# A change to a kernel

A Trainium2 kernel in raw Bass. Each change is traced through the code before it is run; then its result is given, and at the end why.

## The inputs

From the reference program:

~~~python
kernel_name = 'mk_seq_postln_d1_jaxref_r4_af8b33'
~~~

The reference program's inputs, by name, type and shape:

~~~text
L0_attn_x: float32 [8, 1024, 256]
L0_attn_Wq1: float32 [256, 256]
L0_attn_Wq2: float32 [256, 256]
L0_attn_Wk1: float32 [256, 256]
L0_attn_Wk2: float32 [256, 256]
L0_attn_Wv: float32 [512, 256]
L0_attn_Wc: float32 [256, 512]
L0_attn_gn_w: float32 [32]
L0_attn_gn_b: float32 [32]
L0_attn_gamma: float32 [32]
L0_attn_lq1: float32 [16, 1, 1]
L0_attn_lk1: float32 [16, 1, 1]
L0_attn_lq2: float32 [16, 1, 1]
L0_attn_lk2: float32 [16, 1, 1]
L0_ffn_wqkv: float32 [2, 256, 1536]
L0_ffn_q_scale: float32 [2, 64]
L0_ffn_k_scale: float32 [2, 64]
L0_ffn_wo: float32 [2, 512, 256]
L0_ffn_ln_g: float32 [2, 256]
L0_ffn_ln_b: float32 [2, 256]
L0_ffn_w1: float32 [2, 256, 1364]
L0_ffn_b1: float32 [2, 1364]
L0_ffn_w2: float32 [2, 682, 256]
L0_ffn_b2: float32 [2, 256]
~~~

## The kernel

This version passes the check below. Parts that the changes do not touch are left out, as marked.

~~~python
import math
from contextlib import ExitStack
import concourse.bass as bass
from concourse import mybir
F32 = mybir.dt.float32
BF16 = mybir.dt.bfloat16
ALU = mybir.AluOpType
ACT = mybir.ActivationFunctionType
AX_X = mybir.AxisListType.X
P = 128
EPS = 1e-5
NEG = -3.0e38
START = 64
HEADS = 16
HS = 16
VC = 2 * HS
LAMBDA_INIT = 0.8 - 0.6 * math.exp(-0.3 * (12 - 1))
SCALE = 1.0 / math.sqrt(HS)
Q_PARTS = (0, 0, 0, 1, 1, 2)
K_PARTS = (0, 1, 2, 0, 1, 0)
KDIM = HS * len(Q_PARTS)
KALL = KDIM + 2
UNROLL = 4
# ... lines 24 to 28 left out
HB = 6
HP = -(-HID // HB)
NORM_SHIFT = 10
def done(n):
    return n + START
def sent(n):
    return 16 * n + START
def max_pieces():
    out = []
    for r in range(8):
        for c0 in range(0, (r + 1) * P, 512):
            c1 = min(c0 + 512, (r + 1) * P)
            out.append((r, c0, c1 - c0, c1 == (r + 1) * P))
    return out
def halves(kb):
    out = []
    for half in range(2):
        lo, hi = max(kb * P, half * 512), (half + 1) * 512
        if lo < hi:
            out.append((half, lo, hi))
# ... lines 49 to 54 stand in the diff
        top = [nc.sbuf_base]
        def sb(name, shape, dt):
            n = 2 if dt == BF16 else 4
            for x in shape[1:]:
                n *= x
            at = (top[0] + 31) // 32 * 32
            top[0] = at + n
            return nc.alloc_sbuf_tensor_at(name, shape, dt, offset=at)
# ... lines 63 to 67 left out
        ps = ctx.enter_context(nc.psum_tensor("ps", [P, 8, 512], F32))
        psb = ps[:, :, :].bitcast(BF16)
        ones = sb("ones", [P, VC], F32)
# ... lines 71 to 77 left out
        causal = sb("causal", [P, 512], F32)
# ... lines 79 to 83 left out
        lam_in = sb("lam_in", [P, 4, HEADS], F32)
        lam_t = sb("lam_t", [P, 2, HEADS], F32)
        nlam = sb("nlam", [P, HEADS, VC], F32)
# ... lines 87 to 89 left out
        qt = sb("qt", [P, UNROLL, 2, 1024], BF16)
        kt = sb("kt", [P, UNROLL, 2, 1024], BF16)
        va = sb("va", [P, 8, 512], F32)
        vs = sb("vs", [P, 2, 8, 2, VC], F32)
        pt = sb("pt", [P, 2, 2, 1024], F32)
        junk = sb("junk", [P, 2, 512], BF16)
        mc = sb("mc", [P, 2, 2, 8], F32)
        mm = sb("mm", [P, 2, 8], F32)
        nm = sb("nm", [P, 2, 2, 8], BF16)
        mt = sb("mt", [32, P], BF16)
        ev = sb("ev", [P, 1024], F32)
# ... lines 101 to 142 left out
        hh = sb("hh", [HP, 2, HB, 512], F32)
# ... lines 144 to 156 left out
        op_ready = [sem(f"op_ready{u}") for u in range(UNROLL)]
        max_full = sem("max_full")
        max_free = sem("max_free")
        mc_done = sem("mc_done")
        mx_done = sem("mx_done")
        nm_done = sem("nm_done")
        mrow_ready = sem("mrow_ready")
        st_full = sem("st_full")
        exp_done = sem("exp_done")
        masked = sem("masked")
        vs_ready = sem("vs_ready")
        pv_done = sem("pv_done")
        ev_done = sem("ev_done")
        ln_done = sem("ln_done")
        rb_done = sem("rb_done")
        wy_done = sem("wy_done")
# ... lines 173 to 243 left out
        dve_passed = sem("dve_passed")
        pool_passed = sem("pool_passed")
# ... lines 246 to 249 left out
        def _(sp):
            sp.dma_start(wqk[:], d["wqk"]).then_inc(w_ready, 16)
            sp.dma_start(wv[:], d["wv"]).then_inc(w_ready, 16)
            sp.dma_start(lam_in[:], d["lam"]).then_inc(w_ready, 16)
            sp.dma_start(gnp[:], d["gnp"]).then_inc(w_ready, 16)
            sp.dma_start(identf[:], d["identf"]).then_inc(w_ready, 16)
            sp.dma_start(wc[:], d["wc"]).then_inc(w_ready, 16)
            with sp.Fori(0, nb) as b:
                sp.wait_ge(z_done, done(b * 4))
                sp.dma_start(xt[:], d["x"][bass.ds(b, 1)].rearrange("a c p t -> p (a c) t")).then_inc(x_ready, 16)
# ... lines 260 to 272 stand in the diff
                def values_out(h):
                    sp.wait_ge(wy_done, done(b * 16 + h + 1))
                    if h == 0:
                        sp.wait_ge(norm_done, done(b * 2))
                        sp.wait_ge(stored, sent(b * 2))
# ... lines 278 to 289 stand in the diff
                        values_out(h - 1)
                values_out(HEADS - 1)
                for half in range(2):
                    sp.wait_ge(norm_done, done(b * 2 + half + 1))
                    sp.dma_start(d["sx"][bass.ds(b, 1), :, :, half * 512:half * 512 + 512].rearrange("a c p t -> p (a c) t"),
                                 z[:, :, half * 512:half * 512 + 512]).then_inc(stored, 16)
            sp.wait_ge(stored, sent(nb * 2))
            with sp.Fori(0, LAYERS) as l:
                sp.wait_ge(storedb, sent(l * (nb * 2)))
                for t, name in ((wqkv, "wqkv"), (tabc, "tabc"), (scl, "scl"), (wo, "wo"), (w1, "w1"), (w2, "w2"),
                                (lnp, "lnp"), (b1, "b1"), (b2, "b2")):
                    src = d[name] if name == "tabc" else d[name][bass.ds(l, 1)].rearrange("a p n -> p (a n)")
# ... lines 302 to 304 left out
                    sp.dma_start(t[:], src).then_inc(wl_ready, 16)
                def load(b):
                    lb = l * nb + b
                    sp.wait_ge(xs_ready, done(lb))
                    sp.dma_start(xin[:], d["sx"][bass.ds(lb, 1)].rearrange("a c p t -> p (a c) t")).then_inc(xin_ready, 16)
                def store(b):
                    lb = l * nb + b
                    for half in range(2):
                        sp.wait_ge(xo_done, done(lb * 4 + 2 * half + 2))
                        sp.dma_start(d["sx"][bass.ds(lb + nb, 1), :, :, half * 512:half * 512 + 512].rearrange("a c p t -> p (a c) t"),
                                     xo[:, :, half * 512:half * 512 + 512]).then_inc(storedb, 16)
                load(0)
                with sp.Fori(0, nb - 1) as b:
# ... lines 318 to 320 left out
            sp.wait_ge(storedb, sent(LAYERS * nb * 2))
            with sp.Fori(0, nb) as b:
                sp.wait_ge(storedc, sent(b * 2))
                sp.dma_start(zc[:], d["sx"][bass.ds(b + LAYERS * nb, 1)].rearrange("a c p t -> p (a c) t")).then_inc(z_ready, 16)
                sp.dma_start(xin[:], d["sx"][bass.ds(b, 1)].rearrange("a c p t -> p (a c) t")).then_inc(z_ready, 16)
                for half in range(2):
                    sp.wait_ge(norm_done, done(nb * 2 + b * 2 + half + 1))
                    sp.dma_start(d["out"][bass.ds(b, 1), :, :, half * 512:half * 512 + 512].rearrange("a c p t -> p (a c) t"),
                                 zc[:, :, half * 512:half * 512 + 512]).then_inc(storedc, 16)
            sp.wait_ge(storedc, sent(nb * 2))
        @block.tensor
        def _(pe):
            pe.wait_ge(w_ready, sent(N_W))
            pe.wait_ge(const_ready, done(8))
            pe.wait_ge(ident_ready, done(1))
            def feature_norm(k, src, ready):
                for half in range(2):
                    ready(half)
                    for c in range(2):
                        mmi = pe.matmul(ps[:, 4 + half, :], mean_w[:], src[:, c, half * 512:half * 512 + 512],
                                        start=c == 0, stop=c == 1)
                    mmi.then_inc(mean_full, 1)
                for half in range(2):
                    pe.wait_ge(sq_done, done(k * 2 + half + 1))
                    for c in range(2):
                        mmi = pe.matmul(ps[:, 6 + half, :], mean_w[:], sq[:, c, :], start=c == 0, stop=c == 1)
                    mmi.then_inc(var_full, 1)
            with pe.Fori(0, nb) as b:
                h0 = pe.snap(b * HEADS)
                pe.wait_ge(x_ready, sent(b + 1))
                pe.wait_ge(norm_done, done(b * 2))
                for s in range(QKV_SLOTS):
# ... lines 353 to 358 left out
                            pe.wait_ge(rest_done, done(b * 16 + (o if o < 8 else o - 8) + 1))
                    for kc in range(2):
                        if 8 <= s < 16:
                            blk = s - 8
                            mmi = pe.matmul(ps[:, s % 4, :], xt[:, kc, blk * P:(blk + 1) * P], wv[:, kc, :],
                                            start=kc == 0, stop=kc == 1)
                        else:
                            c, n, half = k // 8, k % 8 // 2, k % 2
# ... lines 367 to 385 stand in the diff
                        pe.wait_ge(mrow_ready, sent(2 * g + 2))
                    pe.wait_ge(exp_done, done(g * 16 + 2 * kb + i - 1))
                    for half, lo, hi in halves(kb):
                        mmi = pe.matmul(ps[:, 2 * i + half, lo - half * 512:hi - half * 512],
# ... lines 390 to 436 stand in the diff
                    for f in range(4):
                        mmi = pe.matmul(ps[:, n, :], wc[:, f, oc * P:(oc + 1) * P], ya[:, f, half * 512:half * 512 + 512],
                                        start=f == 0, stop=f == 3)
                    mmi.then_inc(out_full, 1)
                feature_norm(b, z, lambda half: pe.wait_ge(z_done, done(b * 4 + 2 * half + 2)))
            with pe.Fori(0, LAYERS) as l:
                pe.wait_ge(k2_ready, done(4))
                pe.wait_ge(wl_ready, sent((l + 1) * N_L))
                pe.sem_inc(pe_passed, 1)
                with pe.Fori(0, nb) as b:
                    lb = pe.snap(l * nb + b)
                    def project(par, n):
                        for kc in range(2):
                            mmi = pe.matmul(ps[:, n, :], xw[:, par, kc, :], wqkv[:, kc, n * 512:n * 512 + 512],
                                            start=kc == 0, stop=kc == 1)
                        return mmi
# ... lines 453 to 457 left out
                    def values(W, par):
                        pe.wait_ge(vt_done, done(W))
                        project(par, 2).then_inc(v_full, 1)
                    def transpose_qk(W, par):
                        pe.wait_ge(rot_done, done(W + 1))
                        for hp in range(4):
                            mmi = pe.transpose(ps[:, 3, hp * P:(hp + 1) * P],
                                               rr[:, 0, 2 * hp:2 * hp + 2, :].rearrange("p h e -> p (h e)"), identf[:])
                        mmi.then_inc(tq_full, 1)
                        pe.wait_ge(t_read, done(W * 5))
                        for hp in range(4):
                            mmi = pe.transpose(ps[:, 6, hp * P:(hp + 1) * P],
                                               rr[:, 1, 2 * hp:2 * hp + 2, :].rearrange("p h e -> p (h e)"), identf[:])
                        mmi.then_inc(t_full, 1)
                    def scores(W, par, hp, first):
                        if hp == 0:
                            pe.wait_ge(tq_read, done(W + 1))
                            pe.wait_ge(t_read, done(W * 5 + 1))
                        pe.wait_ge(s_read, done(W * 4 + hp - 1))
                        n = P if first else 256
                        for q in range(2):
                            mmi = pe.matmul(ps[:, 4 + hp % 2, q * 256:q * 256 + n], qp[:, q, hp, :],
                                            kp[:, hp, :, :].rearrange("p a k -> p (a k)")[:, 0:n], start=True, stop=True)
                        mmi.then_inc(s_full, 1)
                    def transpose_p(W, par, hp, first):
                        pe.wait_ge(p_ready, done(W * 4 + hp + 1))
                        pe.wait_ge(t_read, done(W * 5 + hp + 1))
                        for q in range(2):
                            for a in range(1 if first else 2):
                                mmi = pe.transpose(ps[:, 6, (2 * q + a) * P:(2 * q + a + 1) * P],
                                                   sm[:, hp % 2, q, a * P:(a + 1) * P], identf[:])
                        mmi.then_inc(t_full, 1)
                    def weigh(W, par, hp, first):
# ... lines 491 to 494 left out
                        for a in range(1 if first else 2):
                            for q in range(2):
                                mmi = pe.matmul(ps[64 * q:64 * q + 64, 7, hp * P:(hp + 1) * P],
# ... lines 498 to 529 left out
                    for n, (oc, half) in enumerate([(0, 0), (1, 0), (0, 1), (1, 1)]):
# ... lines 531 to 533 left out
                        for f in range(4):
                            mmi = pe.matmul(ps[:, n, :], wo[:, f, oc * P:(oc + 1) * P], ot[:, f, half * 512:half * 512 + 512],
                                            start=f == 0, stop=f == 3)
                        mmi.then_inc(wo_full, 1)
                    for half in range(2):
                        pe.wait_ge(xm_done, done(lb * 4 + 2 * half + 2))
                        for kc in range(2):
                            mmi = pe.matmul(ps[:, 4 + half, :], mean_w[:],
# ... lines 542 to 544 left out
                    for half in range(2):
                        pe.wait_ge(fs_done, done(lb * 2 + half + 1))
                        for kc in range(2):
                            mmi = pe.matmul(ps[:, 6 + half, :], mean_w[:], sqf[:, kc, :], start=kc == 0, stop=kc == 1)
                        mmi.then_inc(fv_full, 1)
                    for half in range(2):
                        pe.wait_ge(hn_done, done(lb * 4 + 2 * half + 2))
                        for j in range(HB):
                            k = half * HB + j
                            for a, (full, free) in enumerate(((a_full, hh_done), (g_full, ge_done))):
                                if k >= 2:
                                    pe.wait_ge(free, done(lb * 12 + k - 1))
                                for kc in range(2):
                                    mmi = pe.matmul(ps[0:HP, 2 * a + k % 2, :], w1[:, kc, a, j, :],
                                                    cn[:, kc, half * 512:half * 512 + 512], start=kc == 0, stop=kc == 1)
                                mmi.then_inc(full, 1)
                    for half in range(2):
                        pe.wait_ge(hh_done, done(lb * 12 + (half + 1) * HB))
                        for oc in range(2):
                            for j in range(HB):
                                mmi = pe.matmul(ps[:, 4 + 2 * half + oc, :], w2[:, j, oc * P:(oc + 1) * P], hh[:, half, j, :],
# ... lines 566 to 571 left out
        def _(act):
            act.wait_ge(w_ready, sent(N_W))
            act.wait_ge(const_ready, done(8))
            act.wait_ge(lam_ready, done(1))
            act.activation(lam_t[:, :, :], lam_t[:, :, :], ACT.Exp, scale=-1.0).then_inc(lam_ready, 1)
            def feature_norm(k, src):
                for half in range(2):
# ... lines 579 to 585 left out
                    act.activation(rl[:, :], rl[:, :], ACT.Exp, scale=-0.5).then_inc(rs_done, 1)
            act.preload_act_table_set("natural_log_exp_and_others")
            with act.Fori(0, nb) as b:
                h0 = act.snap(b * HEADS)
                def middle(k):
                    act.wait_ge(rest_done, done(b * 16 + k + 1))
                    c, n, half = k // 8, k % 8 // 2, k % 2
                    act.activation(part[:, 1, n, c, half * 512:half * 512 + 512], rest[:, k % 2, :],
                                   ACT.Copy).then_inc(mid_done, 1)
                for s in range(QKV_SLOTS):
                    act.wait_ge(proj_full, done(b * QKV_SLOTS + s + 1))
                    if 8 <= s < 16:
                        if s == 8:
                            middle(7)
                        act.activation(va[:, s - 8, :], ps[:, s % 4, :], ACT.Copy).then_inc(v_done, 1)
                    else:
                        k = s if s < 8 else s - 8
                        c, n, half = k // 8, k % 8 // 2, k % 2
                        act.activation(part[:, 0, n, c, half * 512:half * 512 + 512], ps[:, s % 4, :],
                                       ACT.Copy).then_inc(high_done, 1)
                        if k % 8:
                            middle(k - 1)
                middle(15)
                def exps(g, kb):
                    for i in range(2):
                        act.wait_ge(st_full, done(g * 16 + 2 * kb + i + 1))
                        if i == 0:
                            act.wait_ge(pv_done, done(g * 8 + kb - 1))
# ... lines 614 to 625 stand in the diff
                def group(g0, first, last):
                    for u in range(UNROLL):
# ... lines 628 to 643 stand in the diff
                act.wait_ge(gl_done, done(b + 1))
                act.activation(gl[:, :], gl[:, :], ACT.Exp, scale=-0.5).then_inc(gr_done, 1)
                feature_norm(b, z)
            act.preload_act_table_set("natural_log_exp_and_others")
            with act.Fori(0, LAYERS) as l:
                act.wait_ge(wl_ready, sent((l + 1) * N_L))
                act.wait_ge(k2_ready, done(4))
                with act.Fori(0, nb) as b:
                    lb = act.snap(l * nb + b)
# ... lines 653 to 655 left out
                    def inverse_norms(W):
                        act.wait_ge(ssc_done, done(W + 1))
                        act.activation(rn[:, :], rn[:, :], ACT.Ln, scale=float(2 ** (2 * NORM_SHIFT))).then_inc(lnq_done, 1)
                        act.wait_ge(lnq_done, done(W + 1))
                        act.activation(rn2[:, :], rn[:, :], ACT.Exp, scale=-0.5).then_inc(rn_done, 1)
                    def values(W, par):
                        act.wait_ge(v_full, done(W + 1))
                        act.wait_ge(o_full, done(W * 4))
                        act.activation(vt[:, par, :], ps[:, 2, :], ACT.Copy).then_inc(vt_done, 1)
                    def place_qk(W, par):
                        act.wait_ge(tq_full, done(W + 1))
                        for q in range(2):
                            rows = slice(64 * q, 64 * q + 64)
                            i = act.activation(qp[rows, q, :, :], ps[rows, 3, :].rearrange("p (a k) -> p a k", a=4), ACT.Copy)
                        i.then_inc(tq_read, 1)
                        act.wait_ge(t_full, done(W * 5 + 1))
                        act.activation(kp[:, :, par, :], ps[:, 6, :].rearrange("p (a k) -> p a k", a=4), ACT.Copy).then_inc(t_read, 1)
                    def exps(W, hp, first):
                        act.wait_ge(s_read, done(W * 4 + hp + 1))
                        n = P if first else 256
                        for q in range(2):
                            i = act.activation(sm[:, hp % 2, q, 0:n], sm[:, hp % 2, q, 0:n], ACT.Exp, scale=-1.0,
                                               bias=mxw[:, hp, q:q + 1], accum_out=sumw[:, hp, q:q + 1])
                        i.then_inc(e_done, 1)
                    def place_p(W, hp, first):
# ... lines 681 to 683 left out
                        act.activation(ptw[:, hp % 2, :, :].rearrange("p (q a) k -> p q a k", q=2)[:, :, 0:n, :],
                                       ps[:, 6, :].rearrange("p (q a k) -> p q a k", q=2, a=2)[:, :, 0:n, :],
                                       ACT.Copy).then_inc(t_read, 1)
                    def attend(W, par, first=False, last=False):
                        if not last:
# ... lines 689 to 713 left out
                    for half in range(2):
# ... lines 715 to 725 left out
                        for kc in range(2):
                            act.activation(cn[:, kc, half * 512:half * 512 + 512], cn[:, kc, half * 512:half * 512 + 512],
                                           ACT.Identity, scale=lnp[:, 0, kc:kc + 1], bias=lnp[:, 1, kc:kc + 1]).then_inc(hn_done, 1)
# ... lines 729 to 735 left out
        def _(dve):
            dve.memset(mc[:, :, :, :], NEG).then_inc(const_ready, 1)
            dve.memset(kt[96:128, :, :, :], -1.0).then_inc(const_ready, 1)
            dve.wait_ge(w_ready, sent(N_W))
            dve.tensor_copy(ident_b[:], identf[:]).then_inc(ident_ready, 1)
            dve.tensor_tensor(lam_t[:, :, :], lam_in[:, 0:2, :], lam_in[:, 2:4, :], ALU.mult).then_inc(lam_ready, 1)
            dve.wait_ge(lam_ready, done(2))
            dve.tensor_scalar(lam_t[:, :, :], lam_t[:, :, :], 1.0, None, ALU.add).then_inc(lam_ready, 1)
# ... lines 744 to 748 left out
            dve.tensor_scalar(nlam[:, :, :], lam_t[:, 0, :].unsqueeze(2).broadcast_to([P, HEADS, VC]),
                              -LAMBDA_INIT, None, ALU.add).then_inc(lam_ready, 1)
            dve.tensor_tensor(gsc[:, :], gnp[:, 0:2], gnp[:, 2:3].broadcast_to([P, 2]), ALU.mult).then_inc(lam_ready, 1)
            dve.wait_ge(lam_ready, done(7))
            dve.tensor_scalar(gsc[:, :], gsc[:, :], 1.0 - LAMBDA_INIT, None, ALU.mult).then_inc(lam_ready, 1)
            dve.wait_ge(lam_ready, done(8))
            dve.wait_ge(const_ready, done(8))
            def feature_norm(k, src):
                for half in range(2):
                    zh = src[:, :, half * 512:half * 512 + 512]
                    dve.wait_ge(mean_full, done(k * 2 + half + 1))
                    dve.tensor_tensor(zh, zh, ps[:, 4 + half, :].unsqueeze(1).broadcast_to([P, 2, 512]),
                                      ALU.subtract).then_inc(cen_done, 1)
                for half in range(2):
                    zh = src[:, :, half * 512:half * 512 + 512]
                    dve.wait_ge(rs_done, done(k * 2 + half + 1))
                    dve.tensor_tensor(zh, zh, rl[:, :].unsqueeze(1).broadcast_to([P, 2, 512]),
                                      ALU.mult).then_inc(norm_done, 1)
            with dve.Fori(0, nb) as b:
                h0 = dve.snap(b * HEADS)
                for k in range(16):
                    s = k if k < 8 else k + 8
                    c, n, half = k // 8, k % 8 // 2, k % 2
                    dve.wait_ge(high_done, done(b * 16 + k + 1))
# ... lines 773 to 821 stand in the diff
                for j in range(4):
                    dve.tensor_tensor(ya[:, j, :], ya[:, j, :], yb[:, j, :], ALU.add).then_inc(ysum_done, 1)
                    dve.wait_ge(ysum_done, done(b * 4 + j + 1))
                    for half in range(2):
                        dve.bn_stats(bs[:, j, half, :], ya[:, j, half * 512:half * 512 + 512]).then_inc(bn_done, 1)
                    dve.wait_ge(bn_done, done(b * 8 + 2 * j + 2))
                    dve.sem_inc(dve_passed, 1)
                    dve.bn_aggr(mv[:, j, :], bs[:, j, :, :].rearrange("p a s -> p (a s)")).then_inc(bnag_done, 1)
                dve.wait_ge(gr_done, done(b + 1))
                dve.tensor_scalar(ga[:, :], gl[:, :], gsc[:, 0:1], None, ALU.mult).then_inc(ga_done, 1)
                dve.wait_ge(ga_done, done(b + 1))
                dve.tensor_tensor(gb[:, :], mv[:, :, 0], ga[:, :], ALU.mult).then_inc(gt_done, 1)
                dve.wait_ge(gt_done, done(b + 1))
                dve.tensor_scalar(gb[:, :], gb[:, :], -1.0, gsc[:, 1:2], ALU.mult, ALU.add).then_inc(gb_done, 1)
                dve.wait_ge(gb_done, done(b + 1))
                for j in range(4):
                    dve.tensor_scalar(ya[:, j, :], ya[:, j, :], ga[:, j:j + 1], gb[:, j:j + 1],
                                      ALU.mult, ALU.add).then_inc(yn_done, 1)
                for n, (oc, half) in enumerate([(0, 0), (1, 0), (0, 1), (1, 1)]):
                    dve.wait_ge(out_full, done(b * 4 + n + 1))
                    dve.tensor_tensor(z[:, oc, half * 512:half * 512 + 512], ps[:, n, :],
                                      xt[:, oc, half * 512:half * 512 + 512], ALU.add).then_inc(z_done, 1)
                feature_norm(b, z)
            with dve.Fori(0, LAYERS) as l:
                dve.wait_ge(wl_ready, sent((l + 1) * N_L))
                dve.wait_ge(k2_ready, done(4))
                dve.tensor_tensor(tab[:, :, :, :].rearrange("p w a e -> p w (a e)"), tabc[:, :, :, :].rearrange("p w a e -> p w (a e)"),
                                  scl[:, :, :].rearrange("p a e -> p (a e)").unsqueeze(1).broadcast_to([P, WIN, 4 * LD]),
                                  ALU.mult).then_inc(tab_done, 1)
                dve.wait_ge(tab_done, done(l + 1))
                dve.sem_inc(dve_passed, 1)
                with dve.Fori(0, nb) as b:
                    lb = dve.snap(l * nb + b)
                    W0 = dve.snap(lb * WIN)
                    dve.wait_ge(xin_ready, sent(lb + 1))
                    dve.tensor_copy(xs[:, :, 1:1025], xin[:, :, :]).then_inc(xs_ready, 1)
                    def norms(W):
                        dve.wait_ge(sqw_done, done(W + 1))
                        dve.reduce_sum(rn[:, :], sqw[:, :].rearrange("p (h e) -> p h e", e=LD), AX_X).then_inc(ssq_done, 1)
                        dve.wait_ge(ssq_done, done(W + 1))
                        dve.tensor_scalar(rn[:, :], rn[:, :], 1e-24, None, ALU.max).then_inc(ssc_done, 1)
                    def rotate(w, W, k):
                        src = ps[:, 0:2, :].rearrange("p a (h e) -> p a h e", e=LD)
                        t = tab[:, bass.ds(w, 1), :, :].rearrange("p w (a s) e -> p (w a) s e", s=2)
# ... lines 866 to 870 left out
                        else:
# ... lines 872 to 874 left out
                            lo, frm = (0, 32) if k == 1 else (32, 0)
# ... lines 876 to 888 left out
                    def normalise(W, hp, first):
                        dve.wait_ge(e_done, done(W * 4 + hp + 1))
                        dve.reciprocal(sumw[:, hp, :], sumw[:, hp, :]).then_inc(rc_done, 1)
                        dve.wait_ge(rc_done, done(W * 4 + hp + 1))
                        n = P if first else 256
                        for q in range(2):
                            i = dve.tensor_scalar(sm[:, hp % 2, q, 0:n], sm[:, hp % 2, q, 0:n], sumw[:, hp, q:q + 1], None, ALU.mult)
                        i.then_inc(p_ready, 1)
# ... lines 897 to 926 left out
                    for n, (oc, half) in enumerate([(0, 0), (1, 0), (0, 1), (1, 1)]):
                        dve.wait_ge(wo_full, done(lb * 4 + n + 1))
                        xh = xs[:, oc, 1 + half * 512:1 + half * 512 + 512]
                        dve.tensor_tensor(xh, ps[:, n, :], xh, ALU.add).then_inc(xm_done, 1)
# ... lines 931 to 937 left out
                    for half in range(2):
                        ch = cn[:, :, half * 512:half * 512 + 512]
                        dve.wait_ge(fr_done, done(lb * 2 + half + 1))
                        dve.tensor_tensor(ch, ch, rlf[:, :].unsqueeze(1).broadcast_to([P, 2, 512]), ALU.mult).then_inc(fn_done, 1)
                    for k in range(2 * HB):
                        dve.wait_ge(a_full, done(lb * 12 + k + 1))
                        dve.wait_ge(ge_done, done(lb * 12 + k + 1))
                        dve.scalar_tensor_tensor(hh[:, k // HB, k % HB, :], ps[0:HP, k % 2, :], b1[:, 0, k % HB:k % HB + 1],
                                                 ge[:, k % 2, :], ALU.add, ALU.mult).then_inc(hh_done, 1)
                    dve.wait_ge(storedb, sent(lb * 2))
                    for half in range(2):
                        for oc in range(2):
                            dve.wait_ge(w2_full, done(lb * 4 + half * 2 + oc + 1))
                            dve.scalar_tensor_tensor(xo[:, oc, half * 512:half * 512 + 512], ps[:, 4 + 2 * half + oc, :],
                                                     b2[:, oc:oc + 1], xs[:, oc, 1 + half * 512:1 + half * 512 + 512],
                                                     ALU.add, ALU.add).then_inc(xo_done, 1)
                    dve.wait_ge(xo_done, done(lb * 4 + 4))
            with dve.Fori(0, nb) as b:
                dve.wait_ge(z_ready, sent(b * 2 + 2))
                dve.tensor_tensor(zc[:], zc[:], xin[:], ALU.add).then_inc(zsum_done, 1)
                feature_norm(b + nb, zc)
        @block.gpsimd
        def _(pool):
            for s in counters:
                pool.sem_inc(s, START)
            pool.memset(ones[:], 1.0).then_inc(const_ready, 1)
            pool.memset(mean_w[:], 1.0 / 256).then_inc(const_ready, 1)
            pool.memset(eps_c[:], EPS).then_inc(const_ready, 1)
            pool.memset(causal[:], 0.0).then_inc(const_ready, 1)
            pool.memset(junk[:], 0.0).then_inc(const_ready, 1)
            pool.wait_ge(const_ready, done(7))
            pool.affine_select(out=causal[:], in_=causal[:], compare_op=ALU.is_ge, fill=NEG, base=512 - P,
                               pattern=[[-1, 512]], channel_multiplier=1).then_inc(const_ready, 1)
            pool.wait_ge(lam_ready, done(8))
            with pool.Fori(0, nb) as b:
                h0 = pool.snap(b * HEADS)
                for k in range(16):
                    c, n, half = k // 8, k % 8 // 2, k % 2
# ... lines 976 to 989 stand in the diff
                        for kb in range(8):
                            pool.wait_ge(exp_done, done(g * 16 + 2 * kb + 2))
                            pool.sem_inc(pool_passed, 1)
# ... lines 993 to 1000 stand in the diff
            pool.wait_ge(stored, sent(nb * 2))
            pool.memset(window[:], 0.0).then_inc(k2_ready, 1)
            pool.memset(qp[:], 0.0).then_inc(k2_ready, 1)
            pool.memset(xs[:, :, 0:1], 0.0).then_inc(k2_ready, 1)
            pool.wait_ge(k2_ready, done(3))
            for par in range(2):
                own, prev = window[:, par, par * P:(par + 1) * P], window[:, par, (1 - par) * P:(2 - par) * P]
                pool.affine_select(out=own, in_=own, compare_op=ALU.is_ge, fill=NEG, base=0,
                                   pattern=[[-1, P]], channel_multiplier=1)
                i = pool.affine_select(out=prev, in_=prev, compare_op=ALU.is_ge, fill=NEG, base=0,
                                       pattern=[[1, P]], channel_multiplier=-1)
            i.then_inc(k2_ready, 1)
            with pool.Fori(0, LAYERS) as l:
                with pool.Fori(0, nb) as b:
                    W0 = pool.snap((l * nb + b) * WIN)
                    def combine(W):
                        pool.wait_ge(ra_done, done(W * 3 + 3))
                        flat = lambda t: t[:, :, :, :].rearrange("p a h e -> p (a h e)")
                        pool.tensor_tensor(flat(rr), flat(ra), flat(rr), ALU.add).then_inc(rsum_done, 1)
# ... lines 1020 to 1022 left out
                        pool.tensor_tensor(r3, r3, rn2[:, :].unsqueeze(2).broadcast_to([P, 2 * LHEADS, LD]),
                                           ALU.mult).then_inc(rot_done, 1)
                    def tokens(w, W, par):
                        pool.wait_ge(v_full, done(W - 1))
                        pool.sem_inc(pool_passed, 1)
                        for kc in range(2):
                            i = pool.tensor_copy(xw[:, par, kc, :], xs[:, kc, bass.ds(w * P + (1 - kc), P)])
# ... lines 1030 to 1033 left out
                    with pool.Fori(0, WIN // 2 - 1) as j:
                        w = pool.snap(j * 2)
                        W = pool.snap(W0 + w)
# ... lines 1037 to 1044 left out
    half = np.arange(0, LD, 2, dtype=f)
# ... lines 1046 to 1058 left out
def layouts(inp):
# ... lines 1060 to 1086 left out
    qs, ks = f["ffn_q_scale"], f["ffn_k_scale"]
# ... lines 1088 to 1110 left out
~~~

## The check

Each version is built for the chip and then run in the instruction-level simulator with its race detector on. The run must end, and the outputs must be finite and agree with the reference within bounds. A version can fail by a data race, a semaphore race, a deadlock, NaN or inf, wrong values, a read of memory that it has not written, or a refusal by the build. The simulator fills memory that was never written with NaN and refuses most reads of bytes that still belong to an earlier tile. The race detector takes semaphore waits and drains, with what follows from them, as order. Queue order serves between TensorE's matmuls and transposes, except in the row-tile case below; on another engine it does not order a compute instruction's write after an earlier compute instruction's read, whatever the distance. It also counts as data races, when nothing orders them, two engines on one PSUM bank and 32-partition quadrant, reads included; two matmuls from different row tiles of one tiling mode into one bank and quadrant; and two Pool instructions in which different Q7 cores both read or both write the same 16 partitions, the cores being counted from each operand's start partition. A wait on an engine's compute instruction covers its earlier compute instructions. Most reads of SBUF or PSUM bytes last written under another tensor's name are refused, padding included.

## Change 1, to the kernel above

~~~diff
--- before.py
+++ after.py
@@ -49,6 +49,13 @@
     return out
 PIECES = max_pieces()
 SLOTS = 2 * len(PIECES) + 1
+BESIDE = (4, 4, 3, 3, 3, 2, 2, 3)
+T_AT = 6
+AHEAD = 2 * SLOTS - 1
+def slot_of(k):
+    return k + (k >= T_AT)
+def bank_of(slot):
+    return 6 + slot % 2
 QKV_SLOTS = 24
 def program(nc, d, nb):
     with ExitStack() as ctx:
@@ -260,13 +267,15 @@
                 def operands(h):
                     u, c, p0 = h % UNROLL, h // 8, HS * (h % 8)
                     sp.wait_ge(low_done, done(b * 16 + 8 * c + 8))
-                    sp.wait_ge(st_full, done((b * 16 + h - 3) * 16))
+                    if h >= UNROLL:
+                        sp.wait_ge(st_full, done((b * 16 + h - 3) * 16))
                     for s in range(6):
                         for t, parts, n in ((qt, Q_PARTS, 0), (kt, K_PARTS, 2)):
                             sp.dma_start(t[HS * s:HS * (s + 1), u, :, :],
                                          part[p0:p0 + HS, parts[s], n:n + 2, c, :]).then_inc(op_ready[u], 16)
                 def max_rows(h):
-                    sp.wait_ge(max_free, done((b * 16 + h + 1) * SLOTS))
+                    slot = SLOTS - 1 if h == 0 else AHEAD + (h - 1) * SLOTS + (T_AT if h < HEADS - 1 else 0)
+                    sp.wait_ge(max_free, done(b * HEADS * SLOTS + slot + 1))
                     for a in range(2):
                         sp.dma_start(qt[KDIM + a:KDIM + a + 1, h % UNROLL, :, :].rearrange("p i (k q) -> p (i k) q", q=P),
                                      mt[16 * a:16 * a + 16, :]).then_inc(mrow_ready, 16)
@@ -278,12 +287,12 @@
                     for a, t in ((0, ya), (1, yb)):
                         sp.dma_start(t[VC * (h % 4):VC * (h % 4 + 1), h // 4, :],
                                      wy[32 * a:32 * a + 32, h % 2, :]).then_inc(y_ready[h % 2], 16)
-                operands(0)
-                operands(1)
+                for h in range(3):
+                    operands(h)
                 max_rows(0)
                 for h in range(HEADS):
-                    if h + 2 < HEADS:
-                        operands(h + 2)
+                    if h + 3 < HEADS:
+                        operands(h + 3)
                     if h + 1 < HEADS:
                         max_rows(h + 1)
                     if h:
@@ -367,19 +376,18 @@
                             mmi = pe.matmul(ps[:, s % 4, :], wqk[:, kc, n, c, :], xt[:, kc, half * 512:half * 512 + 512],
                                             start=kc == 0, stop=kc == 1)
                     mmi.then_inc(proj_full, 1)
-                def maxima(g, slot0, u, ks):
-                    for k in ks:
-                        r, c0, w, _ = PIECES[k % 12]
-                        i = k // 12
-                        if k == 0:
-                            pe.wait_ge(op_ready[u], sent((g - u) * 3 + 12))
-                        pe.wait_ge(max_free, done(slot0 + k - 1))
-                        pe.matmul(ps[:, 6 + (u + k) % 2, 0:w], qt[0:KDIM, u, i, r * P:(r + 1) * P],
-                                  kt[0:KDIM, u, i, c0:c0 + w], start=True, stop=True).then_inc(max_full, 1)
-                def max_transpose(g, slot0, u):
+                def piece(g, u, k, slot, parity):
+                    r, c0, w, _ = PIECES[k % 12]
+                    i = k // 12
+                    if k == 0:
+                        pe.wait_ge(op_ready[u], sent((g - u) * 3 + 12))
+                    pe.wait_ge(max_free, done(slot - 1))
+                    pe.matmul(ps[:, bank_of(parity), 0:w], qt[0:KDIM, u, i, r * P:(r + 1) * P],
+                              kt[0:KDIM, u, i, c0:c0 + w], start=True, stop=True).then_inc(max_full, 1)
+                def max_transpose(g, slot, parity):
                     pe.wait_ge(nm_done, done(g + 1))
-                    pe.wait_ge(max_free, done(slot0 + 24 - 1))
-                    pe.transpose(psb[0:32, 6 + u % 2, 0:P], nm[:, :, :, :].rearrange("p a i k -> p (a i k)"),
+                    pe.wait_ge(max_free, done(slot - 1))
+                    pe.transpose(psb[0:32, bank_of(parity), 0:P], nm[:, :, :, :].rearrange("p a i k -> p (a i k)"),
                                  ident_b[:]).then_inc(max_full, 1)
                 def scores(g, u, kb, i):
                     if kb == 0 and i == 0:
@@ -390,47 +398,56 @@
                                         kt[0:KALL, u, i, kb * P:(kb + 1) * P], qt[0:KALL, u, i, lo:hi],
                                         start=True, stop=True)
                     mmi.then_inc(st_full, 1)
-                def values(g, u, kb):
+                def values(g, u, kb, n):
+                    half, lo, hi = halves(kb)[n]
                     if kb == 0:
-                        pe.wait_ge(ev_done, done(g))
-                        pe.wait_ge(vs_ready, done(g + 1))
-                    pe.wait_ge(masked, done(g * 8 + kb + 1))
-                    for half, lo, hi in halves(kb):
-                        for q in range(4):
-                            i = q % 2
-                            w = vs[:, u % 2, kb, i, :] if q < 2 else ones[:]
-                            mmi = pe.matmul(ps[32 * q:32 * q + 32, 4 + half, lo - half * 512:hi - half * 512], w,
-                                            pt[:, kb % 2, i, lo:hi], start=kb == 0, stop=kb == 4 * half + 3)
-                    mmi.then_inc(pv_done, 1)
+                        pe.wait_ge(ev_done, done(g * 2 + half))
+                    if n == 0:
+                        if kb == 0:
+                            pe.wait_ge(vs_ready, done(g + 1))
+                        pe.wait_ge(masked, done(g * 8 + kb + 1))
+                    for q in range(4):
+                        i = q % 2
+                        w = vs[:, u % 2, kb, i, :] if q < 2 else ones[:]
+                        mmi = pe.matmul(ps[32 * q:32 * q + 32, 4 + half, lo - half * 512:hi - half * 512], w,
+                                        pt[:, kb % 2, i, lo:hi], start=kb == 0, stop=kb == 4 * half + 3)
+                    if n == len(halves(kb)) - 1:
+                        mmi.then_inc(pv_done, 1)
                 def group(g0, slots, last):
                     for u in range(UNROLL):
-                        g, more = g0 + u, not (last and u == UNROLL - 1)
-                        nxt, un, sn = g + 1, (u + 1) % UNROLL, slots + (u + 1) * SLOTS
+                        g = g0 + u
+                        nxt, un = g + 1, (u + 1) % UNROLL
+                        one = not (last and u == UNROLL - 1)
+                        two = not (last and u >= UNROLL - 2)
+                        slot, parity, k = slots + u * SLOTS, 1 + u, 0
                         for kb in range(8):
-                            if more and kb < 4:
-                                maxima(nxt, sn, un, range(6 * kb, 6 * kb + 3))
-                            if more and kb == 5:
-                                max_transpose(nxt, sn, un)
+                            steps = [(values, (g, u, kb, n)) for n in range(len(halves(kb)))]
                             if kb < 7:
-                                scores(g, u, kb + 1, 0)
-                            elif more:
-                                scores(nxt, un, 0, 0)
-                            if more and kb < 4:
-                                maxima(nxt, sn, un, range(6 * kb + 3, 6 * kb + 6))
-                            if kb < 7:
-                                scores(g, u, kb + 1, 1)
-                            elif more:
-                                scores(nxt, un, 0, 1)
-                            values(g, u, kb)
-                maxima(h0, h0 * SLOTS, 0, range(24))
-                max_transpose(h0, h0 * SLOTS, 0)
+                                steps = [(scores, (g, u, kb + 1, 0)), (scores, (g, u, kb + 1, 1))] + steps
+                            elif one:
+                                steps = [(scores, (nxt, un, 0, 0)), (scores, (nxt, un, 0, 1))] + steps
+                            if one and not two and kb == 1:
+                                max_transpose(nxt, slot, parity)
+                            for n, (step, args) in enumerate(steps):
+                                step(*args)
+                                while two and k < sum(BESIDE[:kb]) + BESIDE[kb] * (n + 1) // len(steps):
+                                    if k == T_AT:
+                                        max_transpose(nxt, slot + k, parity + k)
+                                    piece(g + 2, (u + 2) % UNROLL, k, slot + slot_of(k), parity + slot_of(k))
+                                    k += 1
+                first = pe.snap(h0 * SLOTS)
+                for k in range(24):
+                    piece(h0, 0, k, first + k, k)
+                max_transpose(h0, first + 24, 24)
+                for k in range(24):
+                    piece(h0 + 1, 1, k, first + (SLOTS + k), SLOTS + k)
                 scores(h0, 0, 0, 0)
                 scores(h0, 0, 0, 1)
                 with pe.Fori(0, HEADS // UNROLL - 1) as j:
                     g0 = pe.snap(b * HEADS + j * UNROLL)
-                    group(g0, pe.snap(g0 * SLOTS), False)
+                    group(g0, pe.snap(g0 * SLOTS + AHEAD), False)
                 g0 = pe.snap(b * HEADS + HEADS - UNROLL)
-                group(g0, pe.snap(g0 * SLOTS), True)
+                group(g0, pe.snap(g0 * SLOTS + AHEAD), True)
                 for n, (oc, half) in enumerate([(0, 0), (1, 0), (0, 1), (1, 1)]):
                     if n == 0:
                         pe.wait_ge(yn_done, done(b * 4 + 4))
@@ -614,12 +631,13 @@
                         act.activation(pt[:, kb % 2, i, kb * P:1024],
                                        ps[:, 2 * i:2 * i + 2, :].rearrange("p a q -> p (a q)")[:, kb * P:1024],
                                        ACT.Exp, scale=SCALE).then_inc(exp_done, 1)
-                def copy_out(g):
-                    act.wait_ge(pv_done, done(g * 8 + 8))
-                    act.wait_ge(wy_done, done(g))
-                    act.activation(ev[:, :], ps[:, 4:6, :].rearrange("p a q -> p (a q)"), ACT.Copy).then_inc(ev_done, 1)
+                def copy_out(g, half):
+                    act.wait_ge(pv_done, done(g * 8 + 4 * half + 4))
+                    if half == 0:
+                        act.wait_ge(wy_done, done(g))
+                    act.activation(ev[:, half * 512:half * 512 + 512], ps[:, 4 + half, :], ACT.Copy).then_inc(ev_done, 1)
                 def invert(g):
-                    act.wait_ge(ev_done, done(g + 1))
+                    act.wait_ge(ev_done, done(g * 2 + 2))
                     act.activation(rb[:, :], ev[64:128, :], ACT.Ln).then_inc(ln_done, 1)
                     act.wait_ge(ln_done, done(g + 1))
                     act.activation(rb[:, :], rb[:, :], ACT.Exp, scale=-1.0).then_inc(rb_done, 1)
@@ -628,16 +646,17 @@
                         g = g0 + u
                         for kb in range(8):
                             exps(g, kb)
-                            if not (first and u == 0):
-                                if kb == 0:
-                                    copy_out(g - 1)
-                                if kb == 1:
-                                    invert(g - 1)
+                            if kb == 5:
+                                copy_out(g, 0)
+                            if kb == 0 and not (first and u == 0):
+                                copy_out(g - 1, 1)
+                            if kb == 1 and not (first and u == 0):
+                                invert(g - 1)
                 group(h0, True, False)
                 with act.Fori(1, HEADS // UNROLL) as j:
                     group(act.snap(b * HEADS + j * UNROLL), False, False)
                 g = act.snap(b * HEADS + HEADS - 1)
-                copy_out(g)
+                copy_out(g, 1)
                 invert(g)
                 act.wait_ge(bnag_done, done(b * 4 + 4))
                 act.activation(gl[:, :], mv[:, :, 1], ACT.Ln, bias=eps_c[:, 0:1]).then_inc(gl_done, 1)
@@ -773,49 +792,67 @@
                     dve.wait_ge(low_done, done(b * 16 + k - 1))
                     dve.tensor_tensor(rest[:, k % 2, :], ps[:, s % 4, :], part[:, 0, n, c, half * 512:half * 512 + 512],
                                       ALU.subtract).then_inc(rest_done, 1)
-                def maxima(g, slot0, u):
-                    for k in range(24):
-                        r, c0, w, diag = PIECES[k % 12]
-                        i, bank = k // 12, 6 + (u + k) % 2
-                        dve.wait_ge(max_full, done(slot0 + k + 1))
-                        if k == 0:
-                            dve.wait_ge(mx_done, done(g))
-                        into = mc[:, i, c0 // 512, r:r + 1]
-                        if diag:
-                            dve.wait_ge(max_free, done(slot0 + k - 1))
-                            dve.sem_inc(dve_passed, 1)
-                            ins = dve.tensor_tensor_reduce(out=junk[:, bank - 6, 0:w], in0=ps[:, bank, 0:w],
-                                                           in1=causal[:, 512 - w:512], scale=1.0, scalar=NEG,
-                                                           op0=ALU.add, op1=ALU.max, accum_out=into)
-                        else:
-                            ins = dve.reduce_max(into, ps[:, bank, 0:w], AX_X)
-                        ins.then_inc(max_free, 1)
-                    dve.wait_ge(max_free, done(slot0 + 24))
+                def piece(g, k, slot, parity):
+                    r, c0, w, diag = PIECES[k % 12]
+                    i, bank = k // 12, bank_of(parity)
+                    dve.wait_ge(max_full, done(slot + 1))
+                    if k == 0:
+                        dve.wait_ge(mx_done, done(g))
+                    into = mc[:, i, c0 // 512, r:r + 1]
+                    if diag:
+                        dve.wait_ge(max_free, done(slot - 1))
+                        dve.sem_inc(dve_passed, 1)
+                        ins = dve.tensor_tensor_reduce(out=junk[:, bank - 6, 0:w], in0=ps[:, bank, 0:w],
+                                                       in1=causal[:, 512 - w:512], scale=1.0, scalar=NEG,
+                                                       op0=ALU.add, op1=ALU.max, accum_out=into)
+                    else:
+                        ins = dve.reduce_max(into, ps[:, bank, 0:w], AX_X)
+                    ins.then_inc(max_free, 1)
+                def two_parts(g, slot):
+                    dve.wait_ge(max_free, done(slot + 1))
                     dve.tensor_tensor(mm[:, :, :], mc[:, :, 0, :], mc[:, :, 1, :], ALU.max).then_inc(mx_done, 1)
                     dve.wait_ge(mx_done, done(g + 1))
                     dve.tensor_copy(nm[:, 0, :, :], mm[:, :, :]).then_inc(mc_done, 1)
                     dve.wait_ge(mc_done, done(g + 1))
                     dve.tensor_tensor(nm[:, 1, :, :], mm[:, :, :], nm[:, 0, :, :], ALU.subtract).then_inc(nm_done, 1)
-                    dve.wait_ge(max_full, done(slot0 + 25))
+                def copy_maxima(g, slot, parity):
+                    dve.wait_ge(max_full, done(slot + 1))
                     dve.wait_ge(mrow_ready, sent(2 * g))
-                    dve.tensor_copy(mt[:, :], psb[0:32, 6 + u % 2, 0:P]).then_inc(max_free, 1)
+                    dve.tensor_copy(mt[:, :], psb[0:32, bank_of(parity), 0:P]).then_inc(max_free, 1)
                 def normalise(g, u):
                     dve.wait_ge(rb_done, done(g + 1))
                     dve.wait_ge(y_ready[u % 2], sent(g - u % 2))
                     dve.tensor_tensor(wy[:, u % 2, :], ev[0:64, :], rb[:, :], ALU.mult).then_inc(wy_done, 1)
-                maxima(h0, dve.snap(h0 * SLOTS), 0)
+                first = dve.snap(h0 * SLOTS)
+                for k in range(24):
+                    piece(h0, k, first + k, k)
+                two_parts(h0, first + 23)
+                copy_maxima(h0, first + 24, 24)
+                for k in range(24):
+                    piece(h0 + 1, k, first + (SLOTS + k), SLOTS + k)
+                two_parts(h0 + 1, first + (SLOTS + 23))
                 def heads(g0, slots, first, last):
                     for u in range(UNROLL):
-                        if not (last and u == UNROLL - 1):
-                            maxima(g0 + u + 1, slots + (u + 1) * SLOTS, (u + 1) % UNROLL)
-                        if not (first and u == 0):
-                            normalise(g0 + (u - 1), (u + 1) % 2)
-                heads(h0, dve.snap(h0 * SLOTS), True, False)
+                        g = g0 + u
+                        slot, parity = slots + u * SLOTS, 1 + u
+                        if not (last and u >= UNROLL - 2):
+                            for k in range(24):
+                                if k == T_AT:
+                                    copy_maxima(g + 1, slot + k, parity + k)
+                                if k == T_AT + 4 and not (first and u == 0):
+                                    normalise(g - 1, (u + 1) % 2)
+                                piece(g + 2, k, slot + slot_of(k), parity + slot_of(k))
+                            two_parts(g + 2, slot + 24)
+                        else:
+                            if u == UNROLL - 2:
+                                copy_maxima(g + 1, slot, parity)
+                            normalise(g - 1, (u + 1) % 2)
+                heads(h0, dve.snap(h0 * SLOTS + AHEAD), True, False)
                 with dve.Fori(1, HEADS // UNROLL - 1) as j:
                     g0 = dve.snap(b * HEADS + j * UNROLL)
-                    heads(g0, dve.snap(g0 * SLOTS), False, False)
+                    heads(g0, dve.snap(g0 * SLOTS + AHEAD), False, False)
                 g0 = dve.snap(b * HEADS + HEADS - UNROLL)
-                heads(g0, dve.snap(g0 * SLOTS), False, True)
+                heads(g0, dve.snap(g0 * SLOTS + AHEAD), False, True)
                 normalise(g0 + UNROLL - 1, 1)
                 for p in range(2):
                     dve.wait_ge(y_ready[p], sent((b + 1) * HEADS))
@@ -976,14 +1013,18 @@
                     pool.wait_ge(mid_done, done(b * 16 + k + 1))
                     pool.tensor_tensor(part[:, 2, n, c, half * 512:half * 512 + 512], rest[:, k % 2, :],
                                        part[:, 1, n, c, half * 512:half * 512 + 512], ALU.subtract).then_inc(low_done, 1)
-                def place_values(g, h, par):
-                    pool.wait_ge(pv_done, done((g - 1) * 8))
-                    pool.sem_inc(pool_passed, 1)
-                    pool.tensor_copy(vs[:, par, :, 0, :], va[:, :, bass.ds(h * VC, VC)])
-                    pool.tensor_tensor(vs[:, par, :, 1, :], va[:, :, bass.ds(h * VC, VC)],
-                                       nlam[:, bass.ds(h, 1), :].broadcast_to([P, 8, VC]), ALU.mult).then_inc(vs_ready, 1)
+                def place_values(g, h, par, i):
+                    v = va[:, :, bass.ds(h * VC, VC)]
+                    if i == 0:
+                        pool.wait_ge(pv_done, done((g - 1) * 8))
+                        pool.sem_inc(pool_passed, 1)
+                        pool.tensor_copy(vs[:, par, :, 0, :], v)
+                    else:
+                        pool.tensor_tensor(vs[:, par, :, 1, :], v, nlam[:, bass.ds(h, 1), :].broadcast_to([P, 8, VC]),
+                                           ALU.mult).then_inc(vs_ready, 1)
                 pool.wait_ge(v_done, done(b * 8 + 8))
-                place_values(h0, 0, 0)
+                place_values(h0, 0, 0, 0)
+                place_values(h0, 0, 0, 1)
                 def heads(g0, hh, last):
                     for u in range(UNROLL):
                         g = g0 + u
@@ -993,8 +1034,8 @@
                             diag = pt[:, kb % 2, :, kb * P:(kb + 1) * P]
                             pool.affine_select(out=diag, in_=diag, compare_op=ALU.is_ge, fill=0.0, base=0,
                                                pattern=[[0, 2], [1, P]], channel_multiplier=-1).then_inc(masked, 1)
-                            if kb == 2 and not (last and u == UNROLL - 1):
-                                place_values(g + 1, hh + u + 1, (u + 1) % 2)
+                            if kb < 2 and not (last and u == UNROLL - 1):
+                                place_values(g + 1, hh + u + 1, (u + 1) % 2, kb)
                 with pool.Fori(0, HEADS // UNROLL - 1) as j:
                     heads(pool.snap(b * HEADS + j * UNROLL), pool.snap(j * UNROLL), False)
                 heads(pool.snap(b * HEADS + HEADS - UNROLL), HEADS - UNROLL, True)
~~~

### Trace

1. The diff, hunk by hunk.
- Constants BESIDE, T_AT = 6, AHEAD, `slot_of` and `bank_of`: slot numbering on max_full/max_free, PSUM banks 6 and 7.
- SP: `operands` loses the st_full wait for h < 4 and runs three heads ahead (qt, kt, op_ready); `max_rows` gets a new max_free target (mt, mrow_ready).
- PE: `piece` replaces `maxima`, and `max_transpose` takes a slot and a parity; `values` handles one half per call (banks 4, 5, ev_done, pv_done); `group` is re-interleaved.
- ACT: `copy_out` is split by half (ev, ev_done twice per head); `invert` waits for 2g+2; calls move to kb 5, 0 and 1.
- DVE: `piece`, `two_parts`, `copy_maxima` (mc, mm, nm, mt, junk), with `normalise` placed inside the piece loop.
- Pool: `place_values` is split over kb 0 and 1 (vs, vs_ready).

2. Slot numbers. PIECES has 4 + 8 = 12 entries, so SLOTS = 25 and AHEAD = 49. In a batch, head 0 uses slots 0..23 and its transpose uses 24; head 1 uses 25..48. While head u runs, slots 49+25u onward hold six pieces, the transpose at +6, then 18 pieces at +7..+24. Heads 0..13 consume 350 slots, ending at 398. Head 14 adds one transpose, slot 399. The total is 400 = 16*25, so the next batch base b*400 agrees. BESIDE sums to 24, so `while two and k < ...` issues all 24 pieces.

3. Do PE and DVE agree on banks? The base g0*25+49 is odd for g0 a multiple of 4, and 25u has u's parity, so `parity = 1 + u` is the slot's true parity on both engines. `done(slot - 1)` means that slot-2, the last user of that bank, has been freed. The bank handover is sound.

4. Does `max_rows` pick the right slot? h = 0 gives 24; h = 1 gives 49+6 = 55, the transpose for head 1; h = 2 gives 80; h = 15 gives 49+350+0 = 399. Each equals a `copy_maxima` slot. `copy_maxima(g + 1)` waits `mrow_ready` at `sent(2 * g)` with its own argument, so earlier rows have left mt.

5. Can the SP overwrite qt or kt early? Heads 0..3 of a batch have no st_full wait, but the loop begins with `sp.wait_ge(z_done, done(b * 4))`. z_done of the previous batch follows out_full, a PE increment issued after all its scores. For h = 4 the wait is st_full at (b*16+1)*16, which is head 0 complete. op_ready[u] reaches 12 per head of that u, matching `(g - u) * 3 + 12`.

6. nm, mm and mc on DVE. Is nm rewritten before the transpose reads it? `two_parts(g + 2)` comes after `copy_maxima(g + 1)`, which waited for max_full of that transpose. The mm write follows a wait on max_free of a later DVE instruction, which covers the earlier reads. `piece` at k = 0 waits `mx_done` for g heads, which protects mc. Clean.

7. Pool. `place_values(g + 1, ..., 0)` waits pv_done at g*8, so head g-1 has finished with vs of that parity. The second part follows on the same queue after that wait and writes another slice. The vs_ready increment sits on the second instruction, whose completion covers the first.

8. `normalise(g - 1)` stands before DVE piece k = 10. Can DVE block PE there? DVE has freed relative slots 0..10, eleven of them. PE piece k = 11, slot 12, needs 11 freed and passes; k = 12 needs 12 and blocks. That is around kb = 3, while `invert(g - 1)` needs only scores for kb = 1 and the previous head's pv_done. No cycle arises from this placement taken alone.

9. Now ev_done. ACT increments it once per half: `copy_out(g, 0)` after exps(g, 5) and `copy_out(g, 1)` later, during head g+1 or, for the last head of a batch, after the loop. Relative to START, the count after all copies of head g-1 is 2g; `copy_out(g, 0)` makes it 2g+1 and `copy_out(g, 1)` makes it 2g+2. `invert` waits done(g*2+2), which agrees with this numbering. All printed increments of ev_done are in `copy_out`.

10. PE waits in `values`: `if kb == 0: pe.wait_ge(ev_done, done(g * 2 + half))`. halves(0) is (0, 0, 512) and (1, 512, 1024). Take b = 0, g = 0. The call n = 0, half 0 waits 64+0, already met once the counters start at 64. The call n = 1, half 1 waits 64+1. Who supplies that first increment? Only `copy_out(0, 0)`.

11. Follow `copy_out(0, 0)`: it stands after exps(0, 5) on ACT and waits `pv_done` at done(0*8 + 0 + 4), that is 68. pv_done rises on `if n == len(halves(kb)) - 1`, so the first increment belongs to values(0, 0, n = 1), the very call that is blocked. ACT stops even earlier: exps(0, 2) waits pv_done at done(1). Exps(0, 0) and (0, 1) pass.

12. Could PE bypass it? The wait is in the PE instruction stream ahead of the matmuls and of every later call. All scores for kb = 2 onward come behind it. So PE waits for ev_done, ACT waits for pv_done, and neither can move. Starting at 64 does not help, since the target carries the same START. The cycle closes in the first head on every schedule.

13. Is something met earlier? Before that point PE runs the projections, pieces of heads 0 and 1, one transpose, scores for kb = 0 and 1 and a few pieces of head 2, whose ordering closed in steps 3 to 6. `copy_out` by half reads one bank, within ACT's reach. New operands are slices of existing tensors, with no added storage. No build refusal shows.

14. Weighing: slots, banks, SP and Pool hand-offs hold. The half 1 wait at done(2g+1) asks for a copy of the same head whose sums are not finished and cannot be before this wait passes. That is certain and comes first, so the forecast is a hang in head 0 of batch 0.

Verdict before the run: it deadlocks (chance of passing: 2 in 100).

### Result

The version deadlocked.

~~~text
DeadlockException: Deadlock detected!
simulate(): machine quiescent with 21 timeline(s) still parked — deadlock:
  Core 0: ACT waits for PE, PE waits for ACT.
  The program has branches, so an instruction said to be still to come may never run.
  Core 0: ACT is stuck at I-4088 (RegisterAlu, just before kernel.py:631): st_full (Sem121) is 68 and must be >= 69. PE I-1152 (Matmult, kernel.py:397) adds 1 on each pass of its loop, and PE is stuck in that loop at I-1222; 127 more instructions would add to it.
  Core 0: PE is stuck at I-1222 (Matmult, kernel.py:412): ev_done (Sem126) is 64 and must be >= 65. ACT I-4132 (Activation, kernel.py:638) would add 1, but comes 20 instructions after I-4088, where ACT is stuck; 15 more instructions would add to it.
  Core 0: SP is stuck at I-211 (DMACopy, kernel.py:280): max_free (Sem116) is 116 and must be >= 120. DVE I-9215 (ISA, kernel.py:805) adds 1 on each pass of its loop, and DVE is stuck in that loop at I-5871; 299 more instructions would add to it.
  Core 0: PL is stuck at I-8367 (EventSemaphore, just before kernel.py:1035): exp_done (Sem122) is 68 and must be >= 70. ACT I-4068 (Activation, 
~~~

## Trying a fix

Step 10 found it: PE at kernel.py:412 wants `ev_done` 65 with 64 present, the half 1 wait of head 0. ACT's increment at line 638 lies behind `st_full` 69. The target must count the previous head's copies: 2g-1 for half 0, 2g for half 1.

~~~diff
--- before.py
+++ after.py
@@ -402,5 +402,5 @@
                     half, lo, hi = halves(kb)[n]
                     if kb == 0:
-                        pe.wait_ge(ev_done, done(g * 2 + half))
+                        pe.wait_ge(ev_done, done(g * 2 + half - 1))
                     if n == 0:
                         if kb == 0:
~~~

Targets become 63 and 64 in head 0, both already met. Later, half 1 needs `copy_out(g - 1, 1)`, which follows `exps(g, 0)` and needs no value sum of head g; half 0 needs `copy_out(g - 1, 0)`. Each bank is still copied before reuse. The new risk is in later heads, never run so far: `wy_done` before `copy_out(g, 0)` needs `normalise` before piece 10, which PE reaches by kb 2. No cycle appears; a hidden race remains possible. Chance of passing: 88 in 100.

The patched version passed the check.

The run confirms the target 2g + half - 1 in the simulator; the patched version was not run on a chip. The patch cures the fault and adds no order beyond each bank's own copy. It gives up no part of the change, and no other printed line needs mending. The forecast's "which follows `exps(g, 0)`" is false for the first head of a later batch: there `copy_out(g - 1, 1)` stands after the previous batch's loop.

## Why change 1 failed

The rule is that a bank's first matmul of head g waits for the copy of the same bank by head g-1. The target 2g + half - 1 for it comes from the order of the calls on ACT, `copy_out(g - 1, 0)` and then `copy_out(g - 1, 1)`, and from the counters' common start. Before the change one copy read both banks and raised ev_done once per head, so `done(g)` covered both. A chip would hang too: the Trainium skill's page on debugging hangs lists unsatisfiable semaphore waits as a cause.

The trace in hindsight. The forecast was right, and step 10 decided it.

Step 11 is false in one detail: "ACT stops even earlier: exps(0, 2) waits pv_done at done(1)". In `exps` the st_full wait comes before the pv_done wait, so ACT parks on st_full and never reaches the other. Step 12 repeats the slip with "ACT waits for pv_done". The cycle is still between PE and ACT, but it closes over ev_done and st_full.

The max_free count fits the slot arithmetic of steps 2 to 4: 52 frees are 49 plus three pieces of head 2, and SP asks for 56, the slot of head 1's transpose included. The patched version still leaves out the st_full wait of step 5 for heads 0 to 3 and passes, so the run agrees with the claim that z_done covers heads 0 to 3.

To carry over. When a copy-out and its semaphore are split into halves, recount each wait for the first head: a head's first write to a bank must wait for the previous head's copy of that half, not for a copy that depends on this write.
